# A change to a kernel

A Trainium2 kernel in Tile for eight cores. Each change is traced through the code before it is run; then its result is given, and at the end why.

## The inputs

From the reference program:

~~~python
kernel_name = 'mk_flamingo_gated_d1_seqx_r4_14b053'
~~~

The reference program's inputs, by name, type and shape, before any split over the cores:

~~~text
x: bfloat16 [32, 100, 256]
ctx_1024: bfloat16 [32, 361, 256]
g_xattn: bfloat16 [1]
g_ffn: bfloat16 [1]
L0_xattn_Wq: bfloat16 [256, 256]
L0_xattn_bq: bfloat16 [256]
L0_xattn_Wk: bfloat16 [256, 256]
L0_xattn_bk: bfloat16 [256]
L0_xattn_Wv: bfloat16 [256, 256]
L0_xattn_bv: bfloat16 [256]
L0_xattn_Wo: bfloat16 [256, 256]
L0_xattn_bo: bfloat16 [256]
L0_ffn_gate_weight: bfloat16 [8, 256]
L0_ffn_gate_bias: bfloat16 [8]
L0_ffn_up_weights: bfloat16 [8, 128, 256]
L0_ffn_down_weights: bfloat16 [8, 256, 128]
L0_ffn_shared_up_weight: bfloat16 [512, 256]
L0_ffn_shared_down_weight: bfloat16 [256, 512]
~~~

## The kernel

This version passes the check below.

~~~python
import numpy as np
import ml_dtypes
import concourse.tile as tile
from concourse import bass, mybir
BF = mybir.dt.bfloat16
F32 = mybir.dt.float32
ACT = mybir.ActivationFunctionType
ALU = mybir.AluOpType
AX = mybir.AxisListType
EIGHT = ("core_a", "core_b", "hbm")
GROUPS = [list(range(8))]
NB, SQ, SK, D, H = 4, 100, 361, 256, 16
KT = ((0, 121), (121, 120), (241, 120))
TT = ((0, 96), (96, 96), (192, 96), (288, 112))
def input_shard_spec():
    return {
        "x": (EIGHT, None, None),
        "ctx_1024": (EIGHT, None, None),
        "L0_ffn_up_weights": (EIGHT, None, None),
        "L0_ffn_down_weights": (EIGHT, None, None),
        "L0_ffn_shared_up_weight": (("core_a", "core_b"), "hbm"),
        "L0_ffn_shared_down_weight": ("hbm", ("core_a", "core_b")),
    }
def kernel(tc, ins, outs):
    nc = tc.nc
    out = outs[0].rearrange("b s d -> (b s) d").rearrange("(r t) d -> r t d", r=8)
    x = ins["x"].rearrange("b s d -> (b s) d")
    ctx = ins["ctx_1024"].rearrange("b s d -> (b s) d")
    ident_np = np.eye(128, dtype=np.float32).astype(ml_dtypes.bfloat16)
    p32 = np.arange(128) % 32
    mask_np = np.stack([(p32 < 16) * 0.25, (p32 >= 16) * 0.25], 1).astype(np.float32)
    ident_d = nc.inline_tensor(ident_np, name="ident_c")
    mask_d = nc.inline_tensor(mask_np, name="mask_c")
    with (
        tc.sbuf_pool(name="const", bufs=1) as cp,
        tc.sbuf_pool(name="work", bufs=2) as wp,
        tc.sbuf_pool(name="pp", bufs=4) as ppool,
        tc.psum_pool(name="scp", bufs=3) as scp,
        tc.psum_pool(name="avp", bufs=1) as avp,
        tc.psum_pool(name="gpp", bufs=4) as gpp,
    ):
        def gp(shape, dt=F32):
            return gpp.tile(shape, dt, name="gp", tag="gp")
        nc.scalar.preload_act_table_set("natural_log_exp_and_others")
        xall = cp.tile([128, 4, D], BF, name="xall")
        cg = [cp.tile([128, 3, D], BF, name=f"ctx{g}") for g in range(4)]
        wk, wq, wv, wo = (cp.tile([128, 2, D], BF, name=n) for n in ("wk", "wq", "wv", "wo"))
        ident = cp.tile([128, 128], BF, name="ident")
        mask = cp.tile([128, 2], F32, name="mask")
        bqk = cp.tile([128, 4], BF, name="bqk")
        gts = cp.tile([128, 2], BF, name="gts")
        gbias = cp.tile([128, 8], BF, name="gbias")
        wup = cp.tile([128, D], BF, name="wup")
        wdn = cp.tile([128, 2, 128], BF, name="wdn")
        wsu = cp.tile([128, 128], BF, name="wsu")
        wsd = cp.tile([128, 128], BF, name="wsd")
        gw = cp.tile([8, D], BF, name="gw")
        bvp = cp.tile([128, 2], BF, name="bvp")
        bor = cp.tile([1, D], BF, name="bor")
        def ctx_load(eng, g):
            if g < 3:
                eng.dma_start(out=cg[g][:], in_=ctx[g * 384:(g + 1) * 384, :].rearrange("(t p) d -> p t d", p=128))
            else:
                eng.dma_start(out=cg[3][:, 0:2, :], in_=ctx[1152:1408, :].rearrange("(t p) d -> p t d", p=128))
                eng.dma_start(out=cg[3][0:36, 2, :], in_=ctx[1408:1444, :])
        def w_load(eng, t, name):
            eng.dma_start(out=t[:], in_=ins[name].rearrange("(k p) d -> p k d", p=128))
        nc.sync.dma_start(out=xall[:96, 0:3, :], in_=x[0:288, :].rearrange("(t p) d -> p t d", p=96))
        nc.scalar.dma_start(out=ident[:], in_=ident_d[:, :])
        nc.sync.dma_start(out=xall[:112, 3, :], in_=x[288:400, :])
        ctx_load(nc.sync, 0)
        nc.scalar.dma_start(out=mask[:], in_=mask_d[:, :])
        w_load(nc.sync, wk, "L0_xattn_Wk")
        nc.scalar.dma_start(out=bqk[:, 0:2], in_=ins["L0_xattn_bq"].rearrange("(k p) -> p k", p=128))
        nc.scalar.dma_start(out=bqk[:, 2:4], in_=ins["L0_xattn_bk"].rearrange("(k p) -> p k", p=128))
        w_load(nc.sync, wq, "L0_xattn_Wq")
        w_load(nc.sync, wv, "L0_xattn_Wv")
        ctx_load(nc.sync, 1)
        nc.sync.dma_start(out=wup[:], in_=ins["L0_ffn_up_weights"].rearrange("e i h -> (e i) h"))
        nc.sync.dma_start(out=wdn[:], in_=ins["L0_ffn_down_weights"].rearrange("e (k p) i -> p (e k) i", p=128))
        nc.sync.dma_start(out=wsu[:], in_=ins["L0_ffn_shared_up_weight"][:, :])
        nc.sync.dma_start(out=wsd[:], in_=ins["L0_ffn_shared_down_weight"][:, :])
        ctx_load(nc.sync, 2)
        ctx_load(nc.sync, 3)
        for u in range(2):
            for c in range(2):
                r0 = c * 128 + u * 64
                nc.sync.dma_start(out=wo[c * 64:c * 64 + 64, u, :], in_=ins["L0_xattn_Wo"][r0:r0 + 64, :])
                nc.sync.dma_start(out=bvp[c * 64:c * 64 + 64, u:u + 1], in_=ins["L0_xattn_bv"][r0:r0 + 64][:, None])
        nc.sync.dma_start(out=bor[:], in_=ins["L0_xattn_bo"][None, :])
        nc.sync.dma_start(out=gts[:, 0:1], in_=ins["g_xattn"][None, :].to_broadcast([128, 1]))
        nc.sync.dma_start(out=gts[:, 1:2], in_=ins["g_ffn"][None, :].to_broadcast([128, 1]))
        nc.sync.dma_start(out=gbias[:], in_=ins["L0_ffn_gate_bias"][None, :].to_broadcast([128, 8]))
        nc.sync.dma_start(out=gw[:], in_=ins["L0_ffn_gate_weight"][:, :])
        ones = cp.tile([128, 2, 32], BF, name="ones")
        nc.vector.memset(ones[:], 0.0)
        nc.vector.memset(ones[:, 0, 0:16], 1.0)
        nc.vector.memset(ones[:, 1, 16:32], 1.0)
        onerow = cp.tile([1, 128], BF, name="onerow")
        nc.vector.memset(onerow[:], 1.0)
        vz = cp.tile([128, 12, 8, 64], BF, name="vz")
        vzu = vz[:].rearrange("p a h e -> p (a h e)").bitcast(mybir.dt.uint32)
        nc.vector.memset(vzu[:, 0:1536], 0)
        nc.gpsimd.memset(vzu[:, 1536:3072], 0)
        epst = cp.tile([128, 1], F32, name="epst")
        nc.vector.memset(epst[:], 1e-5)
        sent = cp.tile([128, 4, 32], F32, name="sent")
        nc.gpsimd.memset(sent[:], 3.0e38)
        sfp = cp.tile([128, 4, 2, 8], F32, name="sfp")
        nc.gpsimd.memset(sfp[:], -3.0e38)
        tg = cp.tile([128, 2], F32, name="tg")
        nc.scalar.activation(tg[:], gts[:], ACT.Exp, scale=2.0)
        nc.vector.tensor_scalar(out=tg[:], in0=tg[:], scalar1=1.0, scalar2=None, op0=ALU.add)
        nc.vector.reciprocal(tg[:], tg[:])
        nc.vector.tensor_scalar(out=tg[:], in0=tg[:], scalar1=-2.0, scalar2=1.0, op0=ALU.mult, op1=ALU.add)
        bm = cp.tile([128, 2, 2], F32, name="bm")
        for c in range(2):
            nc.vector.tensor_scalar(out=bm[:, c, :], in0=mask[:], scalar1=bqk[:, c:c + 1], scalar2=None, op0=ALU.mult)
        def layernorm(src, n, dst):
            st = wp.tile([128, 6], F32, name="st", bufs=4)
            mv = wp.tile([128, 2], F32, name="mv", bufs=4)
            rs = wp.tile([128, 1], F32, name="rs", bufs=4)
            nc.vector.bn_stats(out=st[:n], in_=src)
            nc.vector.bn_aggr(out=mv[:n], in_=st[:n])
            nc.scalar.activation(rs[:n], mv[:n, 1:2], ACT.Ln, bias=epst[:n])
            nc.scalar.activation(rs[:n], rs[:n], ACT.Exp, scale=-0.5)
            nc.vector.tensor_scalar(out=dst, in0=src, scalar1=mv[:n, 0:1], scalar2=rs[:n], op0=ALU.subtract, op1=ALU.mult)
        xnT = cp.tile([128, 2, 400], BF, name="xnT")
        for i, (t0, n) in enumerate(TT):
            xn = wp.tile([128, D], BF, name="xn")
            layernorm(xall[:n, i, :], n, xn[:n])
            ps = gp([128, 2, 128], BF)
            for k in range(2):
                nc.tensor.transpose(ps[:, k, 0:n], xn[:n, k * 128:(k + 1) * 128], ident[:n, :n])
            nc.vector.tensor_copy(xnT[:, :, t0:t0 + n], ps[:, :, 0:n])
        qb = cp.tile([128, 2, 2, 400], BF, name="qb")
        for c in range(2):
            ps = gp([128, 400])
            for k in range(2):
                nc.tensor.matmul(ps[:], wq[:, k, c * 128:(c + 1) * 128], xnT[:, k, :], start=k == 0, stop=k == 1)
            for ab in range(2):
                nc.scalar.activation(qb[:, c, ab, :], ps[:], ACT.Identity, bias=bm[:, c, ab:ab + 1], scale=mask[:, ab:ab + 1])
        ctxT = cp.tile([128, 2, 1444], BF, name="ctxT")
        def ctx_group(g):
            w = 384 if g < 3 else 292
            ps = gp([128, 2, 384], BF)
            for t in range(3):
                n = min(128, w - t * 128)
                for k in range(2):
                    nc.tensor.transpose(ps[:, k, t * 128:t * 128 + n], cg[g][:n, t, k * 128:(k + 1) * 128], ident[:n, :n])
            nc.vector.tensor_copy(ctxT[:, :, g * 384:g * 384 + w], ps[:, :, 0:w])
        kT = cp.tile([128, 2, 1444], BF, name="kT")
        def kproj(b):
            for c in range(2):
                ps = gp([128, SK])
                for k in range(2):
                    nc.tensor.matmul(ps[:], wk[:, k, c * 128:(c + 1) * 128], ctxT[:, k, b * SK:(b + 1) * SK], start=k == 0, stop=k == 1)
                nc.vector.tensor_scalar(out=kT[:, c, b * SK:(b + 1) * SK], in0=ps[:], scalar1=bqk[:, 2 + c:3 + c], scalar2=None, op0=ALU.add)
        def vproj(b):
            for js in ((0,), (1, 2)):
                ps = gp([128, len(js), D])
                for jj, j in enumerate(js):
                    k0, kn = KT[j]
                    for k in range(2):
                        nc.tensor.matmul(ps[:kn, jj, :], ctxT[:, k, b * SK + k0:b * SK + k0 + kn], wv[:, k, :], start=k == 0, stop=k == 1)
                kn = KT[js[0]][1]
                src = ps[:kn].rearrange("p j (h a d) -> p (j h) a d", h=8, a=2)
                dst = vz[:kn, b * 3 + js[0]:b * 3 + js[0] + len(js)].rearrange("p j h e -> p (j h) e")
                base = dst[:, :, 0:16]
                dst4 = bass.AP(tensor=base.tensor, offset=base.offset, ap=[base.ap[0], base.ap[1], [48, 2], base.ap[2]])
                nc.vector.tensor_copy(dst4, src)
        attnT = cp.tile([128, 2, 400], BF, name="attnT")
        def attention(b):
            av = avp.tile([128, 512], F32, name="av")
            for j, (k0, kn) in enumerate(KT):
                for r4 in range(4):
                    u, i = r4 // 2, r4 % 2
                    sc = scp.tile([128, 512], F32, name="sc")
                    r = 32 * r4
                    for c in range(2):
                        nc.tensor.matmul(
                            sc[:kn, c * 200:(c + 1) * 200],
                            kT[r:r + 32, c, b * SK + k0:b * SK + k0 + kn],
                            qb[r:r + 32, c, :, b * SQ:(b + 1) * SQ],
                            start=True, stop=True)
                    if i == 0:
                        p = ppool.tile([128, 2, 400], BF, name="p")
                    nc.scalar.activation(p[:kn, i], sc[:kn, 0:400], ACT.Exp)
                    if i == 0:
                        continue
                    for z in range(2):
                        for ab in range(2):
                            for c in range(2):
                                for i in range(2):
                                    q = 32 * (2 * c + i)
                                    o = av[q:q + 32, z * 256 + u * 100:z * 256 + u * 100 + 100]
                                    w = vz[:kn, b * 3 + j, c * 4 + 2 * u + i, ab * 32:ab * 32 + 32] if z == 0 else ones[:kn, ab, :]
                                    nc.tensor.matmul(o, w, p[:kn, i, c * 200 + ab * 100:c * 200 + ab * 100 + 100],
                                                     start=(j == 0 and u == 0 and z == 0 and ab == 0),
                                                     stop=(j == 2 and ab == 1), skip_group_check=True)
            lz = wp.tile([128, 200], F32, name="lz")
            rz = wp.tile([128, 200], F32, name="rz")
            nc.scalar.activation(lz[:], av[:, 256:456], ACT.Ln)
            nc.scalar.activation(rz[:], lz[:], ACT.Exp, scale=-1.0)
            nc.vector.tensor_tensor(out=attnT[:, :, b * SQ:(b + 1) * SQ], in0=av[:, 0:200].rearrange("p (u q) -> p u q", u=2),
                                    in1=rz[:].rearrange("p (u q) -> p u q", u=2), op=ALU.mult)
        fmine = cp.tile([128, 768], BF, name="fmine")
        fall = cp.tile([128, 8, 768], BF, name="fall")
        gT = cp.tile([128, 2, 8], BF, name="gT")
        bias = cp.tile([128, D], F32, name="bias")
        xb = cp.tile([128, 4, D], F32, name="xb")
        def ffn_weights():
            ps = gp([128, 768], BF)
            for k in range(2):
                nc.tensor.transpose(ps[:, k * 128:(k + 1) * 128], wup[:, k * 128:(k + 1) * 128], ident[:])
                nc.tensor.transpose(ps[:, 384 + k * 128:384 + (k + 1) * 128], wdn[:, k, :], ident[:])
            nc.tensor.transpose(ps[:, 256:384], wsu[:], ident[:])
            nc.tensor.transpose(ps[:, 640:768], wsd[:], ident[:])
            nc.vector.tensor_copy(fmine[:], ps[:])
            with tc.collective(replica_groups=GROUPS, shared_outs=[fall[:]], sems=1) as cc:
                inc = cc.remote_dma_broadcast_einops(fall[:], fmine[:], remote_sem=cc.sems[0], repeat="R p f -> S p R f")
                cc.wait_inc(cc.sems[0], 16, acquire=[fall[:]])
            ps = gp([128, 2, 8], BF)
            for k in range(2):
                nc.tensor.transpose(ps[:, k, :], gw[:, k * 128:(k + 1) * 128], ident[:8, :8])
            nc.vector.tensor_copy(gT[:], ps[:])
            bvb = cp.tile([128, 2, 128], BF, name="bvb")
            nc.vector.tensor_copy(bvb[:], bvp[:].unsqueeze(2).to_broadcast([128, 2, 128]))
            ps = gp([128, D])
            for u in range(2):
                nc.tensor.matmul(ps[:], bvb[:, u, :], wo[:, u, :], start=u == 0, stop=False)
            nc.tensor.matmul(ps[:], onerow[:], bor[:], start=False, stop=True)
            nc.vector.tensor_scalar(out=bias[:], in0=ps[:], scalar1=tg[:, 0:1], scalar2=None, op0=ALU.mult)
            for i, (t0, n) in enumerate(TT):
                nc.gpsimd.tensor_tensor(out=xb[:n, i, :], in0=xall[:n, i, :], in1=bias[:n], op=ALU.add)
        mine = cp.tile([128, 4, D], BF, name="mine")
        def ffn(i):
            t0, n = TT[i]
            ps = gp([128, D])
            for u in range(2):
                nc.tensor.matmul(ps[:n], attnT[:, u, t0:t0 + n], wo[:, u, :], start=u == 0, stop=u == 1)
            x1 = wp.tile([128, D], F32, name="x1")
            nc.vector.scalar_tensor_tensor(out=x1[:n], in0=ps[:n], scalar=tg[:n, 0:1], in1=xb[:n, i, :], op0=ALU.mult, op1=ALU.add)
            xn = wp.tile([128, D], BF, name="xn2")
            layernorm(x1[:n], n, xn[:n])
            ps = gp([128, 2, 128], BF)
            for k in range(2):
                nc.tensor.transpose(ps[:, k, 0:n], xn[:n, k * 128:(k + 1) * 128], ident[:n, :n])
            xT = wp.tile([128, 2, 128], BF, name="xT")
            nc.vector.tensor_copy(xT[:, :, 0:n], ps[:, :, 0:n])
            lg = gp([128, 8])
            for k in range(2):
                nc.tensor.matmul(lg[:n], xT[:, k, 0:n], gT[:, k, :], start=k == 0, stop=k == 1)
            sc = wp.tile([128, 8], F32, name="rsc")
            nc.scalar.activation(sc[:n], lg[:n], ACT.Exp, scale=-1.0)
            nc.vector.tensor_scalar(out=sc[:n], in0=sc[:n], scalar1=1.0, scalar2=None, op0=ALU.add)
            nc.vector.reciprocal(sc[:n], sc[:n])
            sf = sfp[:, i]
            nc.vector.tensor_tensor(out=sf[:n, :, 0:4], in0=sc[:n].rearrange("p (g e) -> p g e", g=2), in1=gbias[:n].rearrange("p (g e) -> p g e", g=2), op=ALU.add)
            t8 = wp.tile([128, 2, 8], F32, name="t8")
            for g in range(2):
                nc.vector.max(out=t8[:n, g, :], in_=sf[:n, g, :])
            gs = wp.tile([128, 2], F32, name="gs")
            nc.vector.tensor_tensor(out=gs[:n], in0=t8[:n, :, 0], in1=t8[:n, :, 1], op=ALU.add)
            mk = wp.tile([128, 8], F32, name="mk")
            for g in range(2):
                nc.vector.scalar_tensor_tensor(out=mk[:n, g * 4:g * 4 + 4], in0=gs[:n, 0:1].to_broadcast([n, 4]), scalar=gs[:n, 1:2],
                                               in1=sf[:n, g, 0:4], op0=ALU.is_ge if g == 0 else ALU.is_lt, op1=ALU.mult)
            m8 = sent[:, i]
            nc.vector.max(out=m8[:n, 0:8], in_=mk[:n])
            rp = wp.tile([128, 8], F32, name="rp")
            nc.vector.match_replace(out=rp[:n], in_to_replace=m8[:n].rearrange("p (a b) -> p a b", b=8)[:, :, 0:2], in_values=mk[:n], imm_value=-3.0e38)
            w8 = wp.tile([128, 8], F32, name="w8")
            ws = wp.tile([128, 1], F32, name="ws")
            nc.vector.scalar_tensor_tensor(out=w8[:n], in0=rp[:n], scalar=-3.0e38, in1=sc[:n], op0=ALU.is_equal, op1=ALU.mult, accum_out=ws[:n])
            nc.vector.tensor_scalar(out=ws[:n], in0=ws[:n], scalar1=1e-20, scalar2=0.4, op0=ALU.add, op1=ALU.mult)
            nc.vector.reciprocal(ws[:n], ws[:n])
            cw = wp.tile([128, 8], BF, name="cw")
            nc.vector.tensor_scalar(out=cw[:n], in0=w8[:n], scalar1=ws[:n], scalar2=None, op0=ALU.mult)
            r2s = []
            for g in range(3):
                ps = gp([128, 4, 128])
                for e in range(4):
                    for k in range(2):
                        lw = fall[:, g * 4 + e, k * 128:(k + 1) * 128] if g < 2 else fall[:, 2 * e + k, 256:384]
                        nc.tensor.matmul(ps[:, e, 0:n], lw, xT[:, k, 0:n], start=k == 0, stop=k == 1)
                r = wp.tile([128, 4, 128], BF, name="r", bufs=3)
                nc.scalar.activation(r[:, :, 0:n], ps[:, :, 0:n], ACT.Relu)
                r2 = wp.tile([128, 4, 128], BF, name="r2", bufs=4)
                if g < 2:
                    pc = gp([128, 4, 128])
                    for e in range(4):
                        nc.tensor.matmul(pc[:, e, 0:n], cw[:n, g * 4 + e:g * 4 + e + 1].to_broadcast([n, 128]), ident[:n, :n], start=True, stop=True)
                    rw = wp.tile([128, 4, 128], BF, name="rw", bufs=3)
                    nc.vector.tensor_tensor(out=rw[:, :, 0:n], in0=r[:, :, 0:n], in1=pc[:, :, 0:n], op=ALU.mult)
                    nc.vector.tensor_tensor(out=r2[:, :, 0:n], in0=r[:, :, 0:n], in1=rw[:, :, 0:n], op=ALU.mult)
                else:
                    nc.vector.tensor_tensor(out=r2[:, :, 0:n], in0=r[:, :, 0:n], in1=r[:, :, 0:n], op=ALU.mult)
                r2s.append(r2)
            ps = gp([128, D])
            for g in range(3):
                for e in range(4):
                    rw_ = fall[:, g * 4 + e, 384:640] if g < 2 else fall[:, 2 * e:2 * e + 2, 640:768]
                    nc.tensor.matmul(ps[:n], r2s[g][:, e, 0:n], rw_, start=(g == 0 and e == 0), stop=(g == 2 and e == 3))
            nc.vector.scalar_tensor_tensor(out=mine[:n, i, :], in0=ps[:n], scalar=tg[:n, 1:2], in1=x1[:n], op0=ALU.mult, op1=ALU.add)
        ctx_group(0)
        kproj(0)
        vproj(0)
        for b in range(4):
            attention(b)
            if b < 3:
                ctx_group(b + 1)
                kproj(b + 1)
                vproj(b + 1)
            if b == 0:
                ffn_weights()
        for i in range(4):
            ffn(i)
        every = [cp.tile([128, 8, D], BF, name=f"every{i}") for i in range(4)]
        with tc.collective(replica_groups=GROUPS, shared_outs=[e[:] for e in every], sems=4) as cc:
            for i, (t0, n) in enumerate(TT):
                cc.remote_dma_broadcast_einops(every[i][:n], mine[:n, i, :], remote_sem=cc.sems[i], repeat="R p f -> S p R f")
            for i, (t0, n) in enumerate(TT):
                cc.wait_inc(cc.sems[i], 16, acquire=[every[i][:n]])
        for i, (t0, n) in enumerate(TT):
            nc.sync.dma_start(out=out[:, t0:t0 + n, :].rearrange("r p d -> p r d"), in_=every[i][:n])
~~~

## The check

Each version is built for the chip and then run in the instruction-level simulator with its race detector on. The run must end, and the outputs must be finite and agree with the reference within bounds. A version can fail by a data race, a semaphore race, a deadlock, NaN or inf, wrong values, a read of memory that it has not written, or a refusal by the build. The simulator fills memory that was never written with NaN and refuses most reads of bytes that still belong to an earlier tile. Tile gives a tile its slot at its first write; tiles of one tag take their slots in the order in which the code first writes them, while other ready work may be reordered; a deadlock over slots is found when the kernel is built.

## Change 1, to the kernel above

~~~diff
--- before.py
+++ after.py
@@ -35,9 +35,9 @@
         tc.sbuf_pool(name="const", bufs=1) as cp,
         tc.sbuf_pool(name="work", bufs=2) as wp,
         tc.sbuf_pool(name="pp", bufs=4) as ppool,
-        tc.psum_pool(name="scp", bufs=3) as scp,
+        tc.psum_pool(name="scp", bufs=4) as scp,
         tc.psum_pool(name="avp", bufs=1) as avp,
-        tc.psum_pool(name="gpp", bufs=4) as gpp,
+        tc.psum_pool(name="gpp", bufs=3) as gpp,
     ):
         def gp(shape, dt=F32):
             return gpp.tile(shape, dt, name="gp", tag="gp")
@@ -65,15 +65,16 @@
                 eng.dma_start(out=cg[3][0:36, 2, :], in_=ctx[1408:1444, :])
         def w_load(eng, t, name):
             eng.dma_start(out=t[:], in_=ins[name].rearrange("(k p) d -> p k d", p=128))
-        nc.sync.dma_start(out=xall[:96, 0:3, :], in_=x[0:288, :].rearrange("(t p) d -> p t d", p=96))
+        nc.sync.dma_start(out=xall[:96, 0:2, :], in_=x[0:192, :].rearrange("(t p) d -> p t d", p=96))
         nc.scalar.dma_start(out=ident[:], in_=ident_d[:, :])
-        nc.sync.dma_start(out=xall[:112, 3, :], in_=x[288:400, :])
         ctx_load(nc.sync, 0)
+        w_load(nc.scalar, wk, "L0_xattn_Wk")
+        w_load(nc.sync, wq, "L0_xattn_Wq")
         nc.scalar.dma_start(out=mask[:], in_=mask_d[:, :])
-        w_load(nc.sync, wk, "L0_xattn_Wk")
         nc.scalar.dma_start(out=bqk[:, 0:2], in_=ins["L0_xattn_bq"].rearrange("(k p) -> p k", p=128))
         nc.scalar.dma_start(out=bqk[:, 2:4], in_=ins["L0_xattn_bk"].rearrange("(k p) -> p k", p=128))
-        w_load(nc.sync, wq, "L0_xattn_Wq")
+        nc.sync.dma_start(out=xall[:96, 2, :], in_=x[192:288, :])
+        nc.sync.dma_start(out=xall[:112, 3, :], in_=x[288:400, :])
         w_load(nc.sync, wv, "L0_xattn_Wv")
         ctx_load(nc.sync, 1)
         nc.sync.dma_start(out=wup[:], in_=ins["L0_ffn_up_weights"].rearrange("e i h -> (e i) h"))
@@ -100,8 +101,8 @@
         nc.vector.memset(onerow[:], 1.0)
         vz = cp.tile([128, 12, 8, 64], BF, name="vz")
         vzu = vz[:].rearrange("p a h e -> p (a h e)").bitcast(mybir.dt.uint32)
-        nc.vector.memset(vzu[:, 0:1536], 0)
-        nc.gpsimd.memset(vzu[:, 1536:3072], 0)
+        for j in range(4):
+            nc.gpsimd.memset(vzu[:, j * 768:(j + 1) * 768], 0)
         epst = cp.tile([128, 1], F32, name="epst")
         nc.vector.memset(epst[:], 1e-5)
         sent = cp.tile([128, 4, 32], F32, name="sent")
@@ -126,20 +127,21 @@
             nc.scalar.activation(rs[:n], rs[:n], ACT.Exp, scale=-0.5)
             nc.vector.tensor_scalar(out=dst, in0=src, scalar1=mv[:n, 0:1], scalar2=rs[:n], op0=ALU.subtract, op1=ALU.mult)
         xnT = cp.tile([128, 2, 400], BF, name="xnT")
-        for i, (t0, n) in enumerate(TT):
-            xn = wp.tile([128, D], BF, name="xn")
-            layernorm(xall[:n, i, :], n, xn[:n])
+        xns = [cp.tile([128, D], BF, name=f"xn{i}") for i in range(4)]
+        qb = cp.tile([128, 2, 2, 400], BF, name="qb")
+        def ln1_t(i):
+            t0, n = TT[i]
             ps = gp([128, 2, 128], BF)
             for k in range(2):
-                nc.tensor.transpose(ps[:, k, 0:n], xn[:n, k * 128:(k + 1) * 128], ident[:n, :n])
+                nc.tensor.transpose(ps[:, k, 0:n], xns[i][:n, k * 128:(k + 1) * 128], ident[:n, :n])
             nc.vector.tensor_copy(xnT[:, :, t0:t0 + n], ps[:, :, 0:n])
-        qb = cp.tile([128, 2, 2, 400], BF, name="qb")
-        for c in range(2):
-            ps = gp([128, 400])
-            for k in range(2):
-                nc.tensor.matmul(ps[:], wq[:, k, c * 128:(c + 1) * 128], xnT[:, k, :], start=k == 0, stop=k == 1)
-            for ab in range(2):
-                nc.scalar.activation(qb[:, c, ab, :], ps[:], ACT.Identity, bias=bm[:, c, ab:ab + 1], scale=mask[:, ab:ab + 1])
+        def qproj(lo, hi):
+            for c in range(2):
+                ps = gp([128, hi - lo])
+                for k in range(2):
+                    nc.tensor.matmul(ps[:], wq[:, k, c * 128:(c + 1) * 128], xnT[:, k, lo:hi], start=k == 0, stop=k == 1)
+                nc.scalar.activation(qb[:, c, 0, lo:hi], ps[:], ACT.Identity, bias=bm[:, c, 0:1], scale=mask[:, 0:1])
+                nc.vector.tensor_scalar(out=qb[:, c, 1, lo:hi], in0=ps[:], scalar1=mask[:, 1:2], scalar2=bm[:, c, 1:2], op0=ALU.mult, op1=ALU.add)
         ctxT = cp.tile([128, 2, 1444], BF, name="ctxT")
         def ctx_group(g):
             w = 384 if g < 3 else 292
@@ -150,14 +152,14 @@
                     nc.tensor.transpose(ps[:, k, t * 128:t * 128 + n], cg[g][:n, t, k * 128:(k + 1) * 128], ident[:n, :n])
             nc.vector.tensor_copy(ctxT[:, :, g * 384:g * 384 + w], ps[:, :, 0:w])
         kT = cp.tile([128, 2, 1444], BF, name="kT")
-        def kproj(b):
-            for c in range(2):
+        def kproj(b, c):
+            if True:
                 ps = gp([128, SK])
                 for k in range(2):
                     nc.tensor.matmul(ps[:], wk[:, k, c * 128:(c + 1) * 128], ctxT[:, k, b * SK:(b + 1) * SK], start=k == 0, stop=k == 1)
                 nc.vector.tensor_scalar(out=kT[:, c, b * SK:(b + 1) * SK], in0=ps[:], scalar1=bqk[:, 2 + c:3 + c], scalar2=None, op0=ALU.add)
-        def vproj(b):
-            for js in ((0,), (1, 2)):
+        def vproj(b, js):
+            if True:
                 ps = gp([128, len(js), D])
                 for jj, j in enumerate(js):
                     k0, kn = KT[j]
@@ -170,40 +172,48 @@
                 dst4 = bass.AP(tensor=base.tensor, offset=base.offset, ap=[base.ap[0], base.ap[1], [48, 2], base.ap[2]])
                 nc.vector.tensor_copy(dst4, src)
         attnT = cp.tile([128, 2, 400], BF, name="attnT")
-        def attention(b):
-            av = avp.tile([128, 512], F32, name="av")
-            for j, (k0, kn) in enumerate(KT):
-                for r4 in range(4):
-                    u, i = r4 // 2, r4 % 2
-                    sc = scp.tile([128, 512], F32, name="sc")
-                    r = 32 * r4
+        UNITS = [(b, j, u) for b in range(4) for j in range(3) for u in range(2)]
+        live = {}
+        def scores(n):
+            b, j, u = UNITS[n]
+            k0, kn = KT[j]
+            scs = [scp.tile([128, 512], F32, name="sc") for _ in range(2)]
+            p = ppool.tile([128, 2, 400], BF, name="p")
+            for c in range(2):
+                for i in range(2):
+                    r = 32 * (2 * u + i)
+                    nc.tensor.matmul(
+                        scs[i][:kn, c * 200:(c + 1) * 200],
+                        kT[r:r + 32, c, b * SK + k0:b * SK + k0 + kn],
+                        qb[r:r + 32, c, :, b * SQ:(b + 1) * SQ],
+                        start=True, stop=True)
+            for i in range(2):
+                nc.scalar.activation(p[:kn, i], scs[i][:kn, 0:400], ACT.Exp)
+            live[n] = p
+        def avstep(n):
+            b, j, u = UNITS[n]
+            kn = KT[j][1]
+            p = live.pop(n)
+            if j == 0 and u == 0:
+                live["av"] = avp.tile([128, 512], F32, name="av")
+            av = live["av"]
+            for z in range(2):
+                for ab in range(2):
                     for c in range(2):
-                        nc.tensor.matmul(
-                            sc[:kn, c * 200:(c + 1) * 200],
-                            kT[r:r + 32, c, b * SK + k0:b * SK + k0 + kn],
-                            qb[r:r + 32, c, :, b * SQ:(b + 1) * SQ],
-                            start=True, stop=True)
-                    if i == 0:
-                        p = ppool.tile([128, 2, 400], BF, name="p")
-                    nc.scalar.activation(p[:kn, i], sc[:kn, 0:400], ACT.Exp)
-                    if i == 0:
-                        continue
-                    for z in range(2):
-                        for ab in range(2):
-                            for c in range(2):
-                                for i in range(2):
-                                    q = 32 * (2 * c + i)
-                                    o = av[q:q + 32, z * 256 + u * 100:z * 256 + u * 100 + 100]
-                                    w = vz[:kn, b * 3 + j, c * 4 + 2 * u + i, ab * 32:ab * 32 + 32] if z == 0 else ones[:kn, ab, :]
-                                    nc.tensor.matmul(o, w, p[:kn, i, c * 200 + ab * 100:c * 200 + ab * 100 + 100],
-                                                     start=(j == 0 and u == 0 and z == 0 and ab == 0),
-                                                     stop=(j == 2 and ab == 1), skip_group_check=True)
-            lz = wp.tile([128, 200], F32, name="lz")
-            rz = wp.tile([128, 200], F32, name="rz")
-            nc.scalar.activation(lz[:], av[:, 256:456], ACT.Ln)
-            nc.scalar.activation(rz[:], lz[:], ACT.Exp, scale=-1.0)
-            nc.vector.tensor_tensor(out=attnT[:, :, b * SQ:(b + 1) * SQ], in0=av[:, 0:200].rearrange("p (u q) -> p u q", u=2),
-                                    in1=rz[:].rearrange("p (u q) -> p u q", u=2), op=ALU.mult)
+                        for i in range(2):
+                            q = 32 * (2 * c + i)
+                            o = av[q:q + 32, z * 256 + u * 100:z * 256 + u * 100 + 100]
+                            w = vz[:kn, b * 3 + j, c * 4 + 2 * u + i, ab * 32:ab * 32 + 32] if z == 0 else ones[:kn, ab, :]
+                            nc.tensor.matmul(o, w, p[:kn, i, c * 200 + ab * 100:c * 200 + ab * 100 + 100],
+                                             start=(j == 0 and u == 0 and z == 0 and ab == 0),
+                                             stop=(j == 2 and ab == 1), skip_group_check=True)
+            if j == 2 and u == 1:
+                lz = wp.tile([128, 200], F32, name="lz")
+                rz = wp.tile([128, 200], F32, name="rz")
+                nc.scalar.activation(lz[:], av[:, 256:456], ACT.Ln)
+                nc.scalar.activation(rz[:], lz[:], ACT.Exp, scale=-1.0)
+                nc.vector.tensor_tensor(out=attnT[:, :, b * SQ:(b + 1) * SQ], in0=av[:, 0:200].rearrange("p (u q) -> p u q", u=2),
+                                        in1=rz[:].rearrange("p (u q) -> p u q", u=2), op=ALU.mult)
         fmine = cp.tile([128, 768], BF, name="fmine")
         fall = cp.tile([128, 8, 768], BF, name="fall")
         gT = cp.tile([128, 2, 8], BF, name="gT")
@@ -220,6 +230,7 @@
             with tc.collective(replica_groups=GROUPS, shared_outs=[fall[:]], sems=1) as cc:
                 inc = cc.remote_dma_broadcast_einops(fall[:], fmine[:], remote_sem=cc.sems[0], repeat="R p f -> S p R f")
                 cc.wait_inc(cc.sems[0], 16, acquire=[fall[:]])
+        def ffn_consts():
             ps = gp([128, 2, 8], BF)
             for k in range(2):
                 nc.tensor.transpose(ps[:, k, :], gw[:, k * 128:(k + 1) * 128], ident[:8, :8])
@@ -239,15 +250,17 @@
             ps = gp([128, D])
             for u in range(2):
                 nc.tensor.matmul(ps[:n], attnT[:, u, t0:t0 + n], wo[:, u, :], start=u == 0, stop=u == 1)
-            x1 = wp.tile([128, D], F32, name="x1")
+            x1 = wp.tile([128, D], F32, name="x1", bufs=4)
             nc.vector.scalar_tensor_tensor(out=x1[:n], in0=ps[:n], scalar=tg[:n, 0:1], in1=xb[:n, i, :], op0=ALU.mult, op1=ALU.add)
             xn = wp.tile([128, D], BF, name="xn2")
             layernorm(x1[:n], n, xn[:n])
+            yield
             ps = gp([128, 2, 128], BF)
             for k in range(2):
                 nc.tensor.transpose(ps[:, k, 0:n], xn[:n, k * 128:(k + 1) * 128], ident[:n, :n])
             xT = wp.tile([128, 2, 128], BF, name="xT")
             nc.vector.tensor_copy(xT[:, :, 0:n], ps[:, :, 0:n])
+            yield
             lg = gp([128, 8])
             for k in range(2):
                 nc.tensor.matmul(lg[:n], xT[:, k, 0:n], gT[:, k, :], start=k == 0, stop=k == 1)
@@ -277,45 +290,81 @@
             nc.vector.reciprocal(ws[:n], ws[:n])
             cw = wp.tile([128, 8], BF, name="cw")
             nc.vector.tensor_scalar(out=cw[:n], in0=w8[:n], scalar1=ws[:n], scalar2=None, op0=ALU.mult)
-            r2s = []
+            rs = []
             for g in range(3):
                 ps = gp([128, 4, 128])
                 for e in range(4):
                     for k in range(2):
                         lw = fall[:, g * 4 + e, k * 128:(k + 1) * 128] if g < 2 else fall[:, 2 * e + k, 256:384]
                         nc.tensor.matmul(ps[:, e, 0:n], lw, xT[:, k, 0:n], start=k == 0, stop=k == 1)
-                r = wp.tile([128, 4, 128], BF, name="r", bufs=3)
+                r = wp.tile([128, 4, 128], BF, name="r", bufs=6)
                 nc.scalar.activation(r[:, :, 0:n], ps[:, :, 0:n], ACT.Relu)
-                r2 = wp.tile([128, 4, 128], BF, name="r2", bufs=4)
-                if g < 2:
-                    pc = gp([128, 4, 128])
-                    for e in range(4):
-                        nc.tensor.matmul(pc[:, e, 0:n], cw[:n, g * 4 + e:g * 4 + e + 1].to_broadcast([n, 128]), ident[:n, :n], start=True, stop=True)
-                    rw = wp.tile([128, 4, 128], BF, name="rw", bufs=3)
-                    nc.vector.tensor_tensor(out=rw[:, :, 0:n], in0=r[:, :, 0:n], in1=pc[:, :, 0:n], op=ALU.mult)
-                    nc.vector.tensor_tensor(out=r2[:, :, 0:n], in0=r[:, :, 0:n], in1=rw[:, :, 0:n], op=ALU.mult)
-                else:
-                    nc.vector.tensor_tensor(out=r2[:, :, 0:n], in0=r[:, :, 0:n], in1=r[:, :, 0:n], op=ALU.mult)
-                r2s.append(r2)
+                rs.append(r)
+                if g == 2:
+                    r2s = wp.tile([128, 4, 128], BF, name="r2s", bufs=2)
+                    nc.gpsimd.tensor_tensor(out=r2s[:, :, 0:n], in0=r[:, :, 0:n], in1=r[:, :, 0:n], op=ALU.mult)
+                yield
+            r2 = []
+            for g in range(2):
+                pc = gp([128, 4, 128])
+                for e in range(4):
+                    nc.tensor.matmul(pc[:, e, 0:n], cw[:n, g * 4 + e:g * 4 + e + 1].to_broadcast([n, 128]), ident[:n, :n], start=True, stop=True)
+                rw = wp.tile([128, 4, 128], BF, name="rw", bufs=3)
+                nc.vector.tensor_tensor(out=rw[:, :, 0:n], in0=rs[g][:, :, 0:n], in1=pc[:, :, 0:n], op=ALU.mult)
+                t = wp.tile([128, 4, 128], BF, name="r2", bufs=4)
+                nc.vector.tensor_tensor(out=t[:, :, 0:n], in0=rs[g][:, :, 0:n], in1=rw[:, :, 0:n], op=ALU.mult)
+                r2.append(t)
+            r2.append(r2s)
+            yield
             ps = gp([128, D])
-            for g in range(3):
+            for gi, g in enumerate((2, 0, 1)):
                 for e in range(4):
                     rw_ = fall[:, g * 4 + e, 384:640] if g < 2 else fall[:, 2 * e:2 * e + 2, 640:768]
-                    nc.tensor.matmul(ps[:n], r2s[g][:, e, 0:n], rw_, start=(g == 0 and e == 0), stop=(g == 2 and e == 3))
+                    nc.tensor.matmul(ps[:n], r2[g][:, e, 0:n], rw_, start=(gi == 0 and e == 0), stop=(gi == 2 and e == 3))
             nc.vector.scalar_tensor_tensor(out=mine[:n, i, :], in0=ps[:n], scalar=tg[:n, 1:2], in1=x1[:n], op0=ALU.mult, op1=ALU.add)
-        ctx_group(0)
-        kproj(0)
-        vproj(0)
+            yield
+        gens = [ffn(i) for i in range(4)]
+        F = lambda i: lambda: next(gens[i])
+        fill = {n: [] for n in range(32)}
+        for b in range(3):
+            for dn, f in ((0, lambda b=b: ctx_group(b + 1)), (1, lambda b=b: kproj(b + 1, 0)), (2, lambda b=b: kproj(b + 1, 1)),
+                          (3, lambda b=b: vproj(b + 1, (0,))), (4, lambda b=b: vproj(b + 1, (1, 2)))):
+                fill[6 * b + dn].append(f)
+        fill[0] += [lambda: ln1_t(2), lambda: ln1_t(3), lambda: qproj(200, 400)]
+        fill[1].append(ffn_weights)
+        fill[2].append(ffn_consts)
         for b in range(4):
-            attention(b)
-            if b < 3:
-                ctx_group(b + 1)
-                kproj(b + 1)
-                vproj(b + 1)
-            if b == 0:
-                ffn_weights()
-        for i in range(4):
-            ffn(i)
+            for dn in (7, 9, 10, 11, 12, 14, 16):
+                fill.setdefault(6 * b + dn, []).append(F(b))
+        pe = tc.manual_schedule(engines={mybir.EngineType.PE})
+        with pe:
+            for i in range(4):
+                t0, n = TT[i]
+                layernorm(xall[:n, i, :], n, xns[i][:n])
+            warm = cp.tile([128, 512], BF, name="warm")
+            nc.vector.memset(warm[:], 0.0)
+            wps = gp([128, 512])
+            for _ in range(9):
+                nc.tensor.matmul(wps[:], warm[:, 0:128], warm[:], start=True, stop=True)
+            ln1_t(0)
+            ln1_t(1)
+            ctx_group(0)
+            qproj(0, 200)
+            kproj(0, 0)
+            kproj(0, 1)
+            scores(0)
+            vproj(0, (0,))
+            vproj(0, (1, 2))
+            for n in range(24):
+                if n < 23:
+                    scores(n + 1)
+                for f in fill[n]:
+                    f()
+                avstep(n)
+            for n in sorted(fill):
+                if n >= 24:
+                    for f in fill[n]:
+                        f()
         every = [cp.tile([128, 8, D], BF, name=f"every{i}") for i in range(4)]
         with tc.collective(replica_groups=GROUPS, shared_outs=[e[:] for e in every], sems=4) as cc:
             for i, (t0, n) in enumerate(TT):
~~~

### Trace

1. The diff, in order.
 - Pools: `scp` goes 3 to 4 and `gpp` 4 to 3. `avp` stays at 1.
 - Loads: `x` arrives in three DMAs (tiles 0-1, tile 2, tile 3), and `wk` moves to the scalar queue.
 - The zeroing of `vz` becomes four GpSimd memsets of 768 words.
 - LN1 splits into `xns`, `ln1_t(i)` and `qproj(lo, hi)`, touching `xnT` and `qb`.
 - `kproj` and `vproj` take one piece per call.
 - `attention` becomes `scores(n)` and `avstep(n)`, with tags `sc`, `p`, `av`.
 - `ffn_consts` is split from `ffn_weights`.
 - `ffn` becomes a generator; `x1`, `r`, `r2s`, `r2` get new counts, and the order of the down products changes.
 - The driver is rewritten: `fill`, a PE `manual_schedule`, `warm`, and 24 units.

2. PSUM space. Each tile is at most one bank: `[128, 512]` F32 is 2048 bytes, and `[128, 2, 384]` BF is 1536. The banks come to 4 + 1 + 3 = 8, and the Trainium skill's PSUM page gives eight per partition. This fits exactly.

3. Loads. Tiles 0 and 1 are `xall[:96, 0:2, :]` from rows 0 to 191, tile 2 is rows 192 to 287, and tile 3 is rows 288 to 399. Every row that `layernorm(xall[:n, i, :], ...)` reads has a writer. `wk`, `wq`, `mask` and `bqk` are still loaded whole.

4. Memsets of `vz`. The tile holds 12·8·64 = 6144 bf16, or 3072 words. The four ranges are 0:768, 768:1536, 1536:2304 and 2304:3072, so it is covered. They precede `vproj` in code order, and the destination is SBUF, which GpSimd may write.

5. LN1 and the Q projection: are all columns that `qproj(0, 200)` reads written first? The read is `xnT[:, k, lo:hi]`, that is columns 0 to 199. The writer is `nc.vector.tensor_copy(xnT[:, :, t0:t0 + n], ps[:, :, 0:n])`. From `TT = ((0, 96), (96, 96), (192, 96), (288, 112))`, `ln1_t(0)` writes columns 0 to 95 and `ln1_t(1)` writes 96 to 191. Columns 192 to 199 belong to `ln1_t(2)`.

6. Where is `ln1_t(2)` called? The driver issues `ln1_t(0)`, `ln1_t(1)`, `ctx_group(0)`, `qproj(0, 200)`. `ln1_t(2)` sits in `fill[0] += [lambda: ln1_t(2), lambda: ln1_t(3), lambda: qproj(200, 400)]`, which runs at n = 0, after `scores(0)` and both first V projections. PE order is held to the written order by `manual_schedule`. A tracked dependency would also make the later write wait for the earlier read, not precede it. Nothing else writes `xnT`: it is a fresh tile in the bufs=1 `const` pool with no memset. The matmul `xnT[:, k, lo:hi]` therefore streams eight columns on 128 partitions, for both k, that were never written.

7. Does a later line mend it? `qproj(200, 400)` reads columns 200 to 399 and writes `qb[:, c, :, 200:400]`. Columns 192 to 199 of `qb` are never computed again. They are queries 92 to 99 of batch 1, read by `qb[r:r + 32, c, :, b * SQ:(b + 1) * SQ]` with b = 1. The simulator's filling of such bytes is NaN, and PSUM columns 192 to 199, then `qb`, the scores of units 6 to 11 and `attnT` all depend on such bytes. This is on every schedule.

8. K and V projections. `kproj(b+1, c)` runs at units 6b+1 and 6b+2, while `scores(6(b+1))` is issued at n = 6b+5. For b = 2 it reads `ctxT` columns 1083 to 1443; groups 2 and 3 cover 768 to 1443, and group 3 is issued at n = 12, earlier. `vproj` runs at 6b+3 and 6b+4, before `avstep(6b+6)`. These close.

9. Could the score slots deadlock? Unit n takes two `sc` slots, and `scores(n + 1)` takes the other two. Unit n+2 waits for the Exps of unit n, which depend only on earlier PE work. `p` has four slots with two live. `av` is one slot: `avstep(6)` waits for the reads of the previous `av`, which depend on `avstep(5)`. No cycle appears.

10. Row tiles in `scores`. With i alternating, successive matmuls use different row groups but different tiles, `scs[0]` and `scs[1]`, hence different banks. The PSUM page forbids different row tiles in one bank at once; within one bank both c products use the same rows. In `avstep`, the operands start at partition 0, and the `start` flag falls on each output quadrant's first matmul, at j, u, z, ab all zero. Later columns find clear bits and overwrite. This matches that page's one-`first_mm` idiom.

11. The `ffn` generator. It has seven yields: one after LN, one after `xT`, three in the g loop, one after `r2`, and one at the end. The seven offsets 7, 9, 10, 11, 12, 14, 16 drive exactly seven `next` calls. For b = 3 the last is unit 34, kept by `setdefault` and reached by `sorted(fill)`. `ffn(0)` starts at n = 7, after `avstep(5)`; `ffn(1)` at 13 after `avstep(11)`, whose tokens 96 to 191 lie in batches 0 and 1. `r` needs three slots per tile and has six. `r2s` multiplies on GpSimd with SBUF operands only. Each `gp` tile is drained before the next piece needs more than three. `fall` and `gT` are produced at n = 1 and 2. Clean.

12. Weighing. Slots, banks, generator steps and batch dependencies close. The one fault is certain on every schedule and comes very early: `qproj(0, 200)` reads eight `xnT` columns whose only writer is issued later, because 200 is a batch boundary while the token tiles end at 192. The first event is the read of unwritten bytes. The forecast is a failure by a read of never-written memory, with a NaN report as the nearest alternative.

Verdict before the run: it reads memory that it has not written, or goes out of bounds (chance of passing: 2 in 100).

### Result

The version read memory that it had not written, or went out of bounds.

~~~text
concourse.bass_interp.WorkerFailure: Worker process crashed during simulation: 1 (exit code 1), 2 (exit code 1), 3 (exit code 1), 4 (exit code 1), 5 (exit code 1), 7 (exit code 1), 8 (exit code 1)
Worker 1 raised RuntimeError: Attempt to read data for sbuf tensor xnT_191 (id: 35) accessed memory that's partially uninitialized
(The other workers' errors are in this exception's `raised`, and on stderr.)
~~~

## Trying a fix

Step 5 found it: `xnT` in the message is the source of `qproj(0, 200)`, whose columns 192 to 199 have no earlier writer. A repair can end the first projection at token tile 1's end, 192, and start the second there, which also computes `qb` 192 to 199.

~~~diff
--- before.py
+++ after.py
@@ -331,5 +331,5 @@
                           (3, lambda b=b: vproj(b + 1, (0,))), (4, lambda b=b: vproj(b + 1, (1, 2)))):
                 fill[6 * b + dn].append(f)
-        fill[0] += [lambda: ln1_t(2), lambda: ln1_t(3), lambda: qproj(200, 400)]
+        fill[0] += [lambda: ln1_t(2), lambda: ln1_t(3), lambda: qproj(192, 400)]
         fill[1].append(ffn_weights)
         fill[2].append(ffn_consts)
@@ -350,5 +350,5 @@
             ln1_t(1)
             ctx_group(0)
-            qproj(0, 200)
+            qproj(0, 192)
             kproj(0, 0)
             kproj(0, 1)
~~~

Both projections now read only columns written before them, and their ranges tile 0 to 399. Units 0 to 5 need `qb` columns 0 to 99; columns 100 to 199 are complete at n = 0, before `scores(6)` is issued at n = 5. The 208-column F32 tile takes 832 bytes, within a bank. What remains is a fault hidden later, such as a slot deadlock under the fixed PE order or a race, though the counts close. Chance of passing: 88 in 100.

The patched version passed the check.

The run confirms that ending the first projection at 192 and starting the second there passes the simulator's check; the patched version was not run on a chip. The patch cures the fault and keeps the split projection, the unit driver and the fixed PE order. It defers eight more columns of the Q projection to n = 0. Neither hunk was run alone. Calling `ln1_t(2)` before `qproj(0, 200)` is another place to mend.

## Why change 1 failed

The rule comes from the code (a read needs a write ordered before it) and from the check, which refuses a matmul's read of bytes never written. Before the change, all four tiles of `TT` were copied into `xnT` ahead of the first projection. A chip would be harmed too: queries 92 to 99 of batch 1 would be projected from leftover SBUF bytes and, in the failing version, never recomputed.

The trace in hindsight. The forecast was right. Step 5 decided it with the column ranges, and steps 6 and 7 showed that the only writer comes later and that nothing mends `qb`.

A statement in step 1 is false: it lists `r2` among the tiles that get new counts, but the diff keeps `name="r2", bufs=4`; the counts that change are those of `x1` and `r`, and `r2s` is a new tag with two. The forecast does not rest on it. Step 9's "`p` has four slots with two live" is right, since `scores(n + 1)` precedes `avstep(n)`.

The passing run of the patched version settles the doubts closed in steps 8 to 11 for the simulator only, since those lines stand unchanged there. No second fault showed.

To carry over. When a projection is split into column ranges and part of its input is deferred, compare the range's end with the ends of the tiles already written; a batch boundary (200) need not be a tile boundary (192).
